# A change to a kernel

A Trainium2 kernel in raw Bass. Each change is traced through the code before it is run; then its result is given, and at the end why.

## The inputs

From the reference program:

~~~python
kernel_name = 'mk_adj_resnorm_d2_adj_r2_05a495'
~~~

The reference program's inputs, by name, type and shape:

~~~text
x: float32 [64, 128, 128]
adj: float32 [128, 128]
L0_gnn_Wg0: float32 [128, 128]
L0_gnn_bg0: float32 [128]
L0_gnn_Wg1: float32 [128, 128]
L0_gnn_bg1: float32 [128]
L0_gnn_Wih: float32 [4, 512, 128]
L0_gnn_Whh: float32 [4, 512, 128]
L0_gnn_bih: float32 [4, 512]
L0_gnn_bhh: float32 [4, 512]
L1_gnn_W1: float32 [256, 128]
L1_gnn_b1: float32 [256]
L1_gnn_g1: float32 [256]
L1_gnn_be1: float32 [256]
L1_gnn_W2: float32 [128, 256]
L1_gnn_b2: float32 [128]
L1_gnn_g2: float32 [128]
L1_gnn_be2: float32 [128]
~~~

## The kernel

This version passes the check below. Parts that the changes do not touch are left out, as marked.

~~~python
import concourse.bass as bass
from concourse import mybir
from concourse.alu_op_type import AluOpType as ALU
from contextlib import ExitStack
F32 = mybir.dt.float32
F32R = mybir.dt.float32r
ACT = mybir.ActivationFunctionType
AX = mybir.AxisListType
B, T, D = 64, 128, 128
HID = 256
HALVES = HID // D
GATES = 4
I, F, G, O = range(GATES)
SKIPS = 4
NB = 4
COLS = NB * T
SLOTS = 2
CHUNKS = B // NB
EPS = 1e-5
FUNCS = {I: ACT.Sigmoid, F: ACT.Sigmoid, G: ACT.Tanh, O: ACT.Sigmoid}
ROW_BIH, ROW_BHH = 0, SKIPS * GATES
ROW_BG0 = 2 * SKIPS * GATES
ROW_B1 = ROW_BG0 + 1
ROW_G1 = ROW_B1 + HALVES
ROW_BE1 = ROW_G1 + HALVES
ROW_B2 = ROW_BE1 + HALVES
ROW_G2 = ROW_B2 + 1
ROW_BE2 = ROW_G2 + 1
NROWS = ROW_BE2 + 1
def lstm_plan(p):
    windows = T // p
    per_chunk = 8 if windows % 16 == 0 else 7
    return per_chunk, windows // (per_chunk * SLOTS)
def gates_of(step):
    return [I, G, O] if step == 0 else [I, G, F, O]
def need(engine, counter, value):
    if not (isinstance(value, int) and value <= 0):
        engine.wait_ge(counter, value)
def at_chunk(j, stage):
    c = j - stage
    return None if isinstance(c, int) and not 0 <= c < CHUNKS else c
def pipelined(engine, lag, unroll, iteration):
    first = -(-(lag + SLOTS) // unroll) * unroll
    for j in range(first):
        iteration(j, j % unroll)
    with engine.Fori(first, CHUNKS - unroll + 1, unroll) as j:
        for n in range(unroll):
            iteration(j + n, n)
    for j in range(CHUNKS, CHUNKS + lag):
        iteration(j, j % unroll)
def build(nc, x, adj, Wg0, bg0, Wg1, bg1, Wih, Whh, bih, bhh, W1, b1, g1, be1, W2, b2, g2, be2, out):
    x_v = x.rearrange("b t d -> t b d")
    out_v = out.rearrange("b t d -> t b d")
    kept = ExitStack()
    with kept:
        def sb(name, shape, dt=F32, where=kept):
            return where.enter_context(nc.sbuf_tensor(name, shape, dt))
        def sem(name):
            return kept.enter_context(nc.semaphore(name))
# ... lines 60 to 63 left out
        w1T = sb("w1T", [128, HALVES, D])
# ... lines 65 to 67 left out
        bank = [kept.enter_context(nc.psum_tensor(f"bank{n}", [128, COLS], F32)) for n in range(8)]
# ... lines 69 to 78 left out
def first_gnn(nc, sb, sem, mem, bank, x_v, adj, Wg0, bg0, Wg1, bg1, Wih, Whh, bih, bhh, W1, b1, g1, be1,
              W2, b2, g2, be2, H_hi, H_lo, ident, a_hatT, w1T, w2T, cols, gate_bias, w_hi, w_lo):
    AGG, H1, Z2, H2, CELL = 0, 1, 2, 3, 5
    P1_GATES = gates_of(0)
    NG = len(P1_GATES)
    def tile(name, shape, dt=F32):
        return sb(name, shape, dt, mem)
# ... lines 86 to 94 left out
    bg1_row = tile("bg1_row", [1, D])
    bg1_all = tile("bg1_all", [128, 1, D])
    ones = tile("ones", [128, 128])
    agg_bias = tile("agg_bias", [128, 1, T])
    rows = tile("rows", [NROWS, D])
    w1_nat = tile("w1_nat", [128, HALVES, D])
    w2_nat = tile("w2_nat", [128, HALVES, D])
    GROUPS = [(0, 0)] + [(p, k) for p in range(1, SKIPS) for k in range(2)]
    w_nat = [tile(f"w_nat{n}", [128, GATES, D]) for n in range(len(GROUPS))]
    xs = [tile(f"xs{k}", [128, NB, D]) for k in range(SLOTS)]
    agg = tile("agg", [128, COLS])
    pre1 = tile("pre1", [128, NB, T])
    h1 = tile("h1", [128, NB, T])
    z2 = tile("z2", [128, NB, D])
# ... lines 109 to 115 left out
    h2_bank, z2_bank, h1_bank, agg_bank, spare = bank[NG:NG + 5]
    adj_in, wg_in, small_in, rows_in = sem("adj_in"), sem("wg_in"), sem("small_in"), sem("rows_in")
    w_in = [sem(f"w_in{n}") for n in range(len(GROUPS))]
# ... lines 119 to 126 left out
    root_out = sem("root_out")
    x_in = [sem(f"x_in{k}") for k in range(SLOTS)]
    agg_made, agg_out = sem("agg_made"), sem("agg_out")
    pre1_made, pre1_out = sem("pre1_made"), sem("pre1_out")
    h1_out = sem("h1_out")
    z2_made, z2_out = sem("z2_made"), sem("z2_out")
    h2_made, h2_hi_out, h2_lo_out = sem("h2_made"), sem("h2_hi_out"), sem("h2_lo_out")
    gates_made, gates_out = sem("p1_gates_made"), sem("p1_gates_out")
    cell_made, tanh_out = sem("p1_cell_made"), sem("p1_tanh_out")
    state_made, state_hi_out = sem("p1_state_made"), sem("p1_state_hi_out")
    P_ADJ, P_ROWS, P_W, P_HAT, P_LSTM = 1, 2, 3, 4, 5
    LATE = {CHUNKS + k: (1 + 2 * k, 2 + 2 * k) for k in range(len(GROUPS) // 2)}
    def group_bank(n):
        return agg_bank if n and n % 2 == 0 else spare
    def by_gate(ap):
        return ap.rearrange("p (g d) -> p g d", g=GATES)
    with nc.Block() as block:
        @block.sync
        def _(sp):
            sp.dma_start(adj_sb[:, :], adj).then_inc(adj_in, 16)
            for k in range(SLOTS):
                sp.dma_start(xs[k][:, :, :], x_v[:, k * NB:(k + 1) * NB, :]).then_inc(x_in[k], 16)
            sp.dma_start(wg0[:, :], Wg0).then_inc(wg_in, 16)
            sp.dma_start(wg1[:, :], Wg1).then_inc(wg_in, 16)
            sp.dma_start(bg1_row[:, :], bg1.rearrange("(o d) -> o d", o=1)).then_inc(wg_in, 16)
            sp.dma_start(w1_nat[:, :, :], W1.rearrange("(n h) d -> h n d", n=HALVES)).then_inc(small_in, 16)
            sp.dma_start(w2_nat[:, :, :], W2.rearrange("o (n h) -> o n h", n=HALVES)).then_inc(small_in, 16)
            with sp.Fori(SLOTS, CHUNKS - SLOTS + 1, SLOTS) as c:
                for k in range(SLOTS):
                    sp.wait_ge(agg_made, c + (k - SLOTS + 1))
                    sp.dma_start(xs[k][:, :, :], x_v[:, bass.ds((c + k) * NB, NB), :]).then_inc(x_in[k], 16)
        @block.gpsimd
        def _(pool):
            nc.gpsimd.memset(ident[:, :], 0.0).then_inc(ident_zero, 1)
            nc.gpsimd.memset(ones[:, :], 1.0).then_inc(ones_made, 1)
            pool.wait_ge(ident_zero, 1)
            nc.gpsimd.affine_select(out=ident[:, :], in_=ident[:, :], compare_op=ALU.not_equal, fill=1.0, base=0,
                                    pattern=[[-1, 128]], channel_multiplier=1).then_inc(ident_made, 1)
        @block.tensor
        def _(pe):
            def weight_group(n):
                pe.wait_ge(w_in[n], 16)
                need(pe, prep_lo, n - 1)
                for g in range(GATES):
                    last = nc.tensor.transpose(group_bank(n)[:, g * D:(g + 1) * D], w_nat[n][:, g, :], ident[:, :])
                last.then_inc(prep_made, 1)
            def early(j):
                if j == 0:
                    pe.wait_ge(rows_in, 16 * 9)
                    nc.tensor.transpose(bank[1][:, 0:NROWS], rows[:, :], ident[0:NROWS, 0:NROWS])
                    pe.wait_ge(act_prep, 1)
                    nc.tensor.matmul(bank[1][:, 128:256], ones[:, :], adjT[:, :], start=True, stop=True).then_inc(prep_made, 1)
                if j == 1:
                    pe.wait_ge(small_in, 32)
                    for n in range(HALVES):
                        nc.tensor.transpose(bank[2][:, n * D:(n + 1) * D], w1_nat[:, n, :], ident[:, :])
                    for n in range(HALVES):
                        last = nc.tensor.transpose(bank[2][:, (2 + n) * D:(3 + n) * D], w2_nat[:, n, :], ident[:, :])
                    last.then_inc(prep_made, 1)
                    pe.wait_ge(dve_prep, 7)
# ... lines 187 to 195 left out
            nc.tensor.transpose(bank[0][:, 256:384], a_norm[:, :], ident[:, :])
            pe.wait_ge(wg_in, 48)
            pe.wait_ge(ones_made, 1)
            nc.tensor.matmul(bank[0][:, 128:256], ones[0:1, :], bg1_row[:, :], start=True, stop=True).then_inc(prep_made, 1)
            pe.wait_ge(act_prep, 1)
            def iteration(j, n):
                c, k = at_chunk(j, CELL), (n - CELL) % SLOTS
                if c is not None:
                    need(pe, gates_out, c * NG)
                    pe.wait_ge(h2_lo_out, c + 1)
                    for g in P1_GATES:
                        ps = gate_bank[g][:, :]
                        nc.tensor.matmul(ps, w_hi[0][0][:, g, :], h2_hi[k][:, :], start=True, stop=False)
                        nc.tensor.matmul(ps, w_hi[0][0][:, g, :], h2_lo[k][:, :], start=False, stop=False)
                        nc.tensor.matmul(ps, w_lo[0][0][:, g, :], h2_hi[k][:, :], start=False, stop=True).then_inc(gates_made, 1)
                c = at_chunk(j, H2)
                if c is not None:
                    pe.wait_ge(z2_out, c + 1)
                    for b in range(NB):
                        last = nc.tensor.matmul(h2_bank[:, b * T:(b + 1) * T], z2[:, b, :], adjT[:, :], start=True, stop=True)
                    last.then_inc(h2_made, 1)
                c = at_chunk(j, Z2)
                if c is not None:
                    pe.wait_ge(h1_out, c + 1)
                    for b in range(NB):
                        last = nc.tensor.matmul(z2_bank[:, b * D:(b + 1) * D], h1[:, b, :], wg1[:, :], start=True, stop=True)
                    last.then_inc(z2_made, 1)
                c = at_chunk(j, H1)
                if c is not None:
                    pe.wait_ge(agg_out, c + 1)
                    nc.tensor.matmul(h1_bank[:, :], wg0[:, :], agg[:, :], start=True, stop=True).then_inc(pre1_made, 1)
                c = at_chunk(j, AGG)
                if c is not None:
                    pe.wait_ge(x_in[n % SLOTS], (c - n % SLOTS) * (16 // SLOTS) + 16)
                    for b in range(NB):
                        last = nc.tensor.matmul(agg_bank[:, b * T:(b + 1) * T], xs[n % SLOTS][:, b, :], adjT[:, :], start=True, stop=True)
                    last.then_inc(agg_made, 1)
                if isinstance(j, int):
                    early(j)
                    for n in LATE.get(j, ()):
                        weight_group(n)
            pipelined(pe, CELL, SLOTS, iteration)
        @block.scalar
        def _(act):
            for n, (p, k) in enumerate(GROUPS):
                if n == 1:
                    act.dma_start(rows[ROW_BIH:ROW_BHH, :], bih.rearrange("p (g h) -> (p g) h", g=GATES)).then_inc(rows_in, 16)
                    act.dma_start(rows[ROW_BHH:ROW_BG0, :], bhh.rearrange("p (g h) -> (p g) h", g=GATES)).then_inc(rows_in, 16)
                    for row, v, size in ((ROW_BG0, bg0, 1), (ROW_B1, b1, HALVES), (ROW_G1, g1, HALVES), (ROW_BE1, be1, HALVES),
                                         (ROW_B2, b2, 1), (ROW_G2, g2, 1), (ROW_BE2, be2, 1)):
                        act.dma_start(rows[row:row + size, :], v.rearrange("(n h) -> n h", n=size)).then_inc(rows_in, 16)
                act.dma_start(w_nat[n][:, :, :], (Wih, Whh)[k][p].rearrange("(g h) d -> h g d", g=GATES)).then_inc(w_in[n], 16)
            def weight_group(n):
                p, k = GROUPS[n]
                act.wait_ge(prep_made, P_LSTM + n)
                nc.scalar.copy(w_hi[p][k][:, :, :], by_gate(group_bank(n)[:, :])).then_inc(prep_hi, 1)
            def early(j):
                if j == 0:
                    act.wait_ge(dve_prep, 5)
                    nc.scalar.activation(degs[:, 6:7], degs[:, 4:5], ACT.Sqrt).then_inc(root_out, 1)
                if j == 1:
                    act.wait_ge(prep_made, P_W)
                    nc.scalar.copy(w1T[:, :, :], bank[2][:, 0:2 * D].rearrange("p (n d) -> p n d", n=HALVES))
                    nc.scalar.copy(w2T[:, :, :], bank[2][:, 2 * D:4 * D].rearrange("p (n d) -> p n d", n=HALVES)).then_inc(act_prep, 1)
                if j == 2:
                    weight_group(0)
            act.wait_ge(prep_made, P_ADJ)
            nc.scalar.copy(adjT[:, :], bank[0][:, 0:T]).then_inc(act_prep, 1)
            nc.scalar.copy(bg1_all[:, 0, :], bank[0][:, 128:256])
            nc.scalar.copy(a_normT[:, :], bank[0][:, 256:384]).then_inc(act_prep, 1)
            def iteration(j, n):
                lstm = at_chunk(j, CELL)
                if lstm is not None:
                    need(act, state_made, lstm)
                    for k, g in enumerate(P1_GATES):
                        act.wait_ge(gates_made, lstm * NG + (k + 1))
                        nc.scalar.activation(gate[g][:, :], gate_bank[g][:, :], FUNCS[g],
                                             bias=gate_bias[:, g:g + 1]).then_inc(gates_out, 1)
                c, k = at_chunk(j, H2), (n - H2) % SLOTS
                if c is not None:
                    act.wait_ge(h2_made, c + 1)
                    nc.scalar.activation(h2_hi[k][:, :], h2_bank[:, :], ACT.Relu).then_inc(h2_hi_out, 1)
                if lstm is not None:
                    act.wait_ge(cell_made, lstm + 1)
                    nc.scalar.activation(cell_tanh[:, :], cell[:, :], ACT.Tanh).then_inc(tanh_out, 1)
                c = at_chunk(j, H1)
                if c is not None:
                    act.wait_ge(pre1_out, c + 1)
                    nc.scalar.activation(h1[:, :, :], pre1[:, :, :], ACT.Relu).then_inc(h1_out, 1)
                c = at_chunk(j, AGG)
                if c is not None:
                    act.wait_ge(agg_made, c + 1)
                    nc.scalar.copy(agg[:, :], agg_bank[:, :]).then_inc(agg_out, 1)
                if isinstance(j, int):
                    early(j)
                    for n in LATE.get(j, ()):
                        weight_group(n)
            pipelined(act, CELL, SLOTS, iteration)
        @block.vector
        def _(dve):
            done = [0]
            def step(ins):
                done[0] += 1
                ins.then_inc(dve_prep, 1)
                dve.wait_ge(dve_prep, done[0])
            def weight_group(n):
                p, k = GROUPS[n]
                dve.wait_ge(prep_hi, n + 1)
                nc.vector.tensor_tensor(w_lo[p][k][:, :, :], by_gate(group_bank(n)[:, :]), w_hi[p][k][:, :, :].bitcast(F32),
                                        ALU.subtract).then_inc(prep_lo, 1)
            def early(j):
                if j == 0:
# ... lines 308 to 312 left out
                    nc.vector.tensor_tensor(gate_bias[:, :], cols[:, ROW_BIH:ROW_BHH], cols[:, ROW_BHH:ROW_BG0], ALU.add)
                    nc.vector.tensor_scalar(agg_bias[:, 0, :], bank[1][:, 128:256], cols[:, ROW_BG0:ROW_BG0 + 1], None,
                                            ALU.mult).then_inc(bias_made, 1)
                    dve.wait_ge(bias_made, 1)
# ... lines 317 to 322 left out
            dve.wait_ge(ident_made, 1)
            step(nc.vector.tensor_tensor(a_norm[:, :], adj_sb[:, :], ident[:, :], ALU.add))
            step(nc.vector.tensor_tensor(a_diag[:, :], a_norm[:, :], ident[:, :], ALU.mult))
            nc.vector.reduce_sum(degs[:, 0:1], a_norm[:, :], AX.X)
            nc.vector.reduce_sum(degs[:, 2:3], a_diag[:, :], AX.X)
            dve.wait_ge(act_prep, 2)
            step(nc.vector.reduce_sum(degs[:, 1:2], a_normT[:, :], AX.X))
            step(nc.vector.tensor_tensor(degs[:, 3:4], degs[:, 0:1], degs[:, 1:2], ALU.add))
            step(nc.vector.tensor_tensor(degs[:, 4:5], degs[:, 3:4], degs[:, 2:3], ALU.subtract))
            def iteration(j, n):
                lstm = at_chunk(j, CELL)
                if lstm is not None:
                    dve.wait_ge(gates_out, lstm * NG + 2)
                    nc.vector.tensor_tensor(cell[:, :], gate[I][:, :], gate[G][:, :], ALU.mult).then_inc(cell_made, 1)
                c, k = at_chunk(j, H2), (n - H2) % SLOTS
                if c is not None:
                    dve.wait_ge(h2_hi_out, c + 1)
                    nc.vector.scalar_tensor_tensor(out=h2_lo[k][:, :], in0=h2_bank[:, :], scalar=0.0, in1=h2_hi[k][:, :].bitcast(F32),
                                                   op0=ALU.max, op1=ALU.subtract).then_inc(h2_lo_out, 1)
                if lstm is not None:
                    dve.wait_ge(gates_out, lstm * NG + 3)
                    dve.wait_ge(tanh_out, lstm + 1)
                    nc.vector.tensor_tensor(state[:, :], gate[O][:, :], cell_tanh[:, :], ALU.mult).then_inc(state_made, 1)
                c = at_chunk(j, Z2)
                if c is not None:
                    dve.wait_ge(z2_made, c + 1)
                    nc.vector.tensor_tensor(z2[:, :, :], z2_bank[:, :].rearrange("p (b t) -> p b t", b=NB),
                                            bg1_all[:, :, :].to_broadcast([128, NB, D]), ALU.add).then_inc(z2_out, 1)
                c = at_chunk(j, H1)
                if c is not None:
                    dve.wait_ge(pre1_made, c + 1)
                    need(dve, h1_out, c)
                    nc.vector.tensor_tensor(pre1[:, :, :], h1_bank[:, :].rearrange("p (b t) -> p b t", b=NB),
                                            agg_bias[:, :, :].to_broadcast([128, NB, T]), ALU.add).then_inc(pre1_out, 1)
                if lstm is not None:
                    here = bass.ds(lstm * NB, NB)
                    by_time = state[:, :].rearrange("p (b t) -> p t b", b=NB)
                    dve.wait_ge(state_made, lstm + 1)
                    nc.vector.tensor_copy(H_hi[:, :, here], by_time).then_inc(state_hi_out, 1)
                    dve.wait_ge(state_hi_out, lstm + 1)
                    nc.vector.tensor_tensor(H_lo[:, :, here], by_time, H_hi[:, :, here].bitcast(F32), ALU.subtract)
                if isinstance(j, int):
                    early(j)
# ... lines 366 to 368 left out
def lstms(nc, sb, sem, mem, bank, H_hi, H_lo, gate_bias, w_hi, w_lo):
    act_sb = [[sb(f"gate{x}{g}", [128, COLS], F32, mem) for g in range(GATES)] for x in range(SLOTS)]
    cell = [sb(f"cell{x}", [128, COLS], F32, mem) for x in range(SLOTS)]
    cell_in = [sb(f"cell_in{x}", [128, COLS], F32, mem) for x in range(SLOTS)]
    cell_tanh = [sb(f"cell_tanh{x}", [128, COLS], F32, mem) for x in range(SLOTS)]
    state = [sb(f"state{x}", [128, COLS], F32, mem) for x in range(SLOTS)]
    state_hi = [sb(f"state_hi{x}", [128, COLS], F32R, mem) for x in range(SLOTS)]
    state_lo = [sb(f"state_lo{x}", [128, COLS], F32R, mem) for x in range(SLOTS)]
    gates_made = [sem(f"gates_made{x}") for x in range(SLOTS)]
    gates_out = [sem(f"gates_out{x}") for x in range(SLOTS)]
    cell_made = [sem(f"cell_made{x}") for x in range(SLOTS)]
    tanh_out = [sem(f"tanh_out{x}") for x in range(SLOTS)]
    state_out = [sem(f"state_out{x}") for x in range(SLOTS)]
# ... lines 382 to 384 left out
    START = 2
# ... lines 386 to 392 left out
    def positions(buf, i, p, per_chunk, x, step):
        first = i * (SLOTS * per_chunk) + x * per_chunk
        grouped = buf[:, 0:T // p * p, :].rearrange("d (w s) b -> d w s b", s=p)
        return grouped[:, bass.ds(first, per_chunk), step, :]
    def earlier(i, p):
        covered, read = (SLOTS * lstm_plan(q)[0] * q for q in (p - 1, p))
        return i * (read // covered) + -(-read // covered)
    with nc.Block() as block:
        @block.gpsimd
        def _(pool):
            for counters in (gates_made, gates_out, cell_made, tanh_out, state_out, forgot, split):
                for x in range(SLOTS):
                    pool.sem_inc(counters[x], START)
        @block.tensor
        def _(pe):
            for p, per_chunk, iters, at, per in plan:
                n = per_chunk * B
                with pe.Fori(0, iters) as i:
                    if p > 2:
                        _, _, _, at0, per0 = plan[p - 3]
                        for y in range(SLOTS):
                            pe.wait_ge(state_out[y], earlier(i, p) * per0["steps"] + at0["steps"])
                    gate_no = 0
                    for step in range(p):
                        gates = gates_of(step)
                        for x in range(SLOTS):
                            pe.wait_ge(gates_out[x], i * per["gates"] + (at["gates"] + gate_no))
                            in_hi = positions(H_hi, i, p, per_chunk, x, step)
                            in_lo = positions(H_lo, i, p, per_chunk, x, step)
                            for g in gates:
                                ps = bank[x * GATES + g][:, 0:n]
                                nc.tensor.matmul(ps, w_hi[p - 1][0][:, g, :], in_hi, start=True, stop=False)
                                nc.tensor.matmul(ps, w_hi[p - 1][0][:, g, :], in_lo, start=False, stop=False)
                                last = nc.tensor.matmul(ps, w_lo[p - 1][0][:, g, :], in_hi, start=False, stop=step == 0)
                                if step == 0:
                                    last.then_inc(gates_made[x], 1)
                        if step > 0:
                            for x in range(SLOTS):
                                pe.wait_ge(state_out[x], i * per["steps"] + (at["steps"] + step))
                                for g in gates:
                                    ps = bank[x * GATES + g][:, 0:n]
                                    nc.tensor.matmul(ps, w_hi[p - 1][1][:, g, :], state_hi[x][:, 0:n], start=False, stop=False)
                                    nc.tensor.matmul(ps, w_hi[p - 1][1][:, g, :], state_lo[x][:, 0:n], start=False, stop=False)
                                    nc.tensor.matmul(ps, w_lo[p - 1][1][:, g, :], state_hi[x][:, 0:n],
                                                     start=False, stop=True).then_inc(gates_made[x], 1)
                        gate_no += len(gates)
        @block.scalar
        def _(act):
            for p, per_chunk, iters, at, per in plan:
                n = per_chunk * B
                def gate_functions(i, x, step, gate_no, which):
                    for k in which:
                        g, j = gates_of(step)[k], (p - 1) * GATES + gates_of(step)[k]
                        act.wait_ge(gates_made[x], i * per["gates"] + (at["gates"] + gate_no + k + 1))
                        nc.scalar.activation(act_sb[x][g][:, 0:n], bank[x * GATES + g][:, 0:n], FUNCS[g],
                                             bias=gate_bias[:, j:j + 1]).then_inc(gates_out[x], 1)
                def tanh_of_cell(i, x, step):
                    act.wait_ge(cell_made[x], i * per["steps"] + (at["steps"] + step + 1))
                    nc.scalar.activation(cell_tanh[x][:, 0:n], cell[x][:, 0:n], ACT.Tanh).then_inc(tanh_out[x], 1)
                with act.Fori(0, iters) as i:
                    gate_no = 0
                    for step in range(p):
                        count = len(gates_of(step))
                        for x in range(SLOTS):
                            if step == 0:
                                act.wait_ge(split[x], i * (2 * per["steps"]) + (2 * (at["steps"] - START) + START - 1))
                            gate_functions(i, x, step, gate_no, range(2))
                            if x > 0:
                                tanh_of_cell(i, x - 1, step)
                            gate_functions(i, x, step, gate_no, range(2, count))
                        tanh_of_cell(i, SLOTS - 1, step)
                        gate_no += count
        @block.vector
        def _(dve):
            base_forgot = START
            for p, per_chunk, iters, at, per in plan:
                n = per_chunk * B
                per_forgot = 2 * (p - 1)
                def cell_input(i, x, step, gate_no):
                    gate = act_sb[x]
                    dve.wait_ge(gates_out[x], i * per["gates"] + (at["gates"] + gate_no + 2))
                    target, counter = (cell[x], cell_made[x]) if step == 0 else (cell_in[x], forgot[x])
                    nc.vector.tensor_tensor(target[:, 0:n], gate[I][:, 0:n], gate[G][:, 0:n], ALU.mult).then_inc(counter, 1)
                def cell_update(i, x, step, gate_no):
                    gate = act_sb[x]
                    dve.wait_ge(gates_out[x], i * per["gates"] + (at["gates"] + gate_no + 3))
                    nc.vector.tensor_tensor(cell[x][:, 0:n], gate[F][:, 0:n], cell[x][:, 0:n], ALU.mult).then_inc(forgot[x], 1)
                    dve.wait_ge(forgot[x], i * per_forgot + (base_forgot + 2 * step))
                    nc.vector.tensor_tensor(cell[x][:, 0:n], cell[x][:, 0:n], cell_in[x][:, 0:n], ALU.add).then_inc(cell_made[x], 1)
                def new_state(i, x, step, gate_no):
                    dve.wait_ge(gates_out[x], i * per["gates"] + (at["gates"] + gate_no + len(gates_of(step))))
                    dve.wait_ge(tanh_out[x], i * per["steps"] + (at["steps"] + step + 1))
                    nc.vector.tensor_tensor(state[x][:, 0:n], act_sb[x][O][:, 0:n], cell_tanh[x][:, 0:n],
                                            ALU.mult).then_inc(split[x], 1)
                def split_state(i, x, step):
                    if step == p - 1:
                        to_hi = positions(H_hi, i, p, per_chunk, x, step)
                        to_lo = positions(H_lo, i, p, per_chunk, x, step)
                        st = state[x][:, 0:n].rearrange("p (w b) -> p w b", b=B)
                    else:
                        to_hi, to_lo, st = state_hi[x][:, 0:n], state_lo[x][:, 0:n], state[x][:, 0:n]
                    done = i * (2 * per["steps"]) + 2 * (at["steps"] - START + step) + START
                    dve.wait_ge(split[x], done + 1)
                    nc.vector.tensor_copy(to_hi, st).then_inc(split[x], 1)
                    dve.wait_ge(split[x], done + 2)
                    nc.vector.tensor_tensor(to_lo, st, to_hi.bitcast(F32), ALU.subtract).then_inc(state_out[x], 1)
                with dve.Fori(0, iters) as i:
                    gate_no = 0
                    for step in range(p):
                        for x in range(SLOTS):
                            cell_input(i, x, step, gate_no)
                            if x > 0:
                                new_state(i, x - 1, step, gate_no)
                            if step > 0:
                                cell_update(i, x, step, gate_no)
                            if x > 0:
                                split_state(i, x - 1, step)
                        new_state(i, SLOTS - 1, step, gate_no)
                        split_state(i, SLOTS - 1, step)
                        gate_no += len(gates_of(step))
                base_forgot += iters * per_forgot
def second_gnn(nc, sb, sem, mem, bank, x_v, out_v, H_hi, H_lo, ident, a_hatT, w1T, w2T, cols):
# ... lines 515 to 517 left out
    RING = 4
# ... lines 519 to 521 left out
    normed = [sb(f"normed{k}", [128, NB, D]) for k in range(RING)]
    hh = [sb(f"hh{k}", [128, HALVES, COLS]) for k in range(SLOTS)]
    agg = [hh[k][:, 0, :] for k in range(SLOTS)]
# ... lines 525 to 541 left out
    eps_made, bn_root, bn_step, bn1_done, bn2_done = (sem(n) for n in ("eps_made", "bn_root", "bn_step", "bn1_done", "bn2_done"))
    hsum_out, hT_made, res_out = (sem(n) for n in ("hsum_out", "hT_made", "res_out"))
    x1_kept = [sem(f"x1_kept{k}") for k in range(SLOTS)]
    st_out, sums_out, sqdiff_out, var_out, root_out, rstd_out, shift_out, part_a, part_b = (
        sem(n) for n in ("st_out", "sums_out", "sqdiff_out", "var_out", "ln_root_out", "rstd_out", "shift_out", "part_a", "part_b"))
    agg_made, agg_out, hid_made, hid_out, bst_out = (sem(n) for n in ("agg2_made", "agg2_out", "hid_made", "hid_out", "bst_out"))
    hh_out, o_made, o_out, ost_out = (sem(n) for n in ("hh_out", "o_made", "o_out", "ost_out"))
    diags_made, shift_all_made, shift_all_out, plus_out, mix_made = (
        sem(n) for n in ("diags_made", "shift_all_made", "shift_all_out", "plus_out", "mix_made"))
    TURN, LN, LN_END, AGG, HIDDEN, STATS = range(6)
    MIX, START, END_DVE, END_ACT = range(4)
    def ln_stats(dve, c, past, k, rows):
        for b in range(NB):
            last = nc.vector.bn_stats(st[k][:, b, :], rows(b))
        last.then_inc(st_out, 1)
    def ln_sums(dve, c, past, k):
        dve.wait_ge(st_out, c + (past + 1))
        nc.vector.tensor_tensor(sums[k][:, :, :], st[k][:, :, 1:3], st[k][:, :, 4:6], ALU.add)
        nc.vector.tensor_tensor(diff[k][:, :, 0], st[k][:, :, 1], st[k][:, :, 4], ALU.subtract).then_inc(sums_out, 1)
    def ln_mean(dve, c, past, k):
# ... lines 562 to 565 left out
    def ln_var(dve, c, past, k):
        dve.wait_ge(sqdiff_out, c + (past + 1))
        nc.vector.tensor_tensor(var_sum[k][:, :, 0], sqdiff[k][:, :, 0], sums[k][:, :, 1], ALU.add).then_inc(var_out, 1)
    def ln_root(act, c, past, k):
        act.wait_ge(var_out, c + (past + 1))
        nc.scalar.activation(root[k][:, :, 0], var_sum[k][:, :, 0], ACT.Sqrt, bias=eps[:, 0:1], scale=1.0 / D).then_inc(root_out, 1)
    def ln_rstd(dve, c, past, k):
        dve.wait_ge(root_out, c + (past + 1))
        nc.vector.reciprocal(rstd[k][:, :, 0], root[k][:, :, 0]).then_inc(rstd_out, 1)
    def ln_shift(dve, c, past, k):
        dve.wait_ge(rstd_out, c + (past + 1))
        nc.vector.scalar_tensor_tensor(out=shift_row[k][:, :, 0], in0=mean[k][:, :, 0], scalar=-1.0, in1=rstd[k][:, :, 0],
                                       op0=ALU.mult, op1=ALU.mult).then_inc(shift_out, 1)
    def ln_by_act(act, c, past, k, rows, target, batches):
        act.wait_ge(shift_out, c + (past + 1))
        for b in batches:
            last = nc.scalar.activation(target[:, b, :], rows(b), ACT.Identity, bias=shift_row[k][:, b, :],
                                        scale=rstd[k][:, b, :])
        last.then_inc(part_a, 1)
    def ln_by_dve(k, rows, target, batches):
        for b in batches:
            last = nc.vector.tensor_scalar(target[:, b, :], rows(b), mean[k][:, b, 0:1], rstd[k][:, b, 0:1],
                                           ALU.subtract, ALU.mult)
        last.then_inc(part_b, 1)
    def res_rows(k):
        return lambda b: res[k][:, b, :]
    def mix_bank(ring):
        return bank[RING + ring]
    def mix_rows(ring):
        return lambda b: mix_bank(ring)[:, b * D:(b + 1) * D]
    ACT1, DVE1 = range(0, 3), range(3, NB)
# ... lines 597 to 610 left out
    def columns(c):
        return bass.ds(c * COLS, COLS)
    def batches_of(c):
        return bass.ds(c * NB, NB)
    with nc.Block() as block:
        @block.sync
        def _(sp):
            def keep(c, k):
                sp.wait_ge(part_a, c + 1)
                sp.wait_ge(part_b, c + 1)
                sp.dma_start(x1[:, batches_of(c), :], normed[k][:, :, :]).then_inc(x1_kept[k], 16)
            for k in range(SLOTS):
                sp.dma_start(xr[k][:, :, :], x_v[:, k * NB:(k + 1) * NB, :]).then_inc(xr_in[k], 16)
            with sp.Fori(SLOTS, CHUNKS - SLOTS + 1, SLOTS) as c:
                for k in range(SLOTS):
                    sp.wait_ge(res_out, c + (k - SLOTS + 1))
                    sp.dma_start(xr[k][:, :, :], x_v[:, batches_of(c + k), :]).then_inc(xr_in[k], 16)
                    keep(c + (k - SLOTS), k)
            for c in range(CHUNKS - SLOTS, CHUNKS):
                keep(c, c % SLOTS)
            with sp.Fori(0, CHUNKS - RING + 1, RING) as c:
                for k in range(RING):
                    sp.wait_ge(part_a, c + (CHUNKS + k + 1))
                    sp.wait_ge(part_b, c + (CHUNKS + k + 1))
                    sp.dma_start(out_v[:, batches_of(c + k), :], normed[k][:, :, :]).then_inc(stored[k], 16)
            for k in range(RING):
                sp.wait_ge(stored[k], 16 * (CHUNKS // RING) + 16)
        @block.gpsimd
        def _(pool):
            for k in range(RING):
                pool.sem_inc(stored[k], 16)
            nc.gpsimd.memset(eps[:, :], EPS).then_inc(eps_made, 1)
            nc.gpsimd.memset(ones[:, :], 1.0).then_inc(ones_made, 1)
            def sum_parts(c, n):
                k = n % SLOTS
                need(pool, hT_made, c + (1 - SLOTS))
                nc.gpsimd.tensor_tensor(h_sum[k][:, :, :].rearrange("p b t -> p t b"), H_hi[:, :, batches_of(c)].bitcast(F32),
                                        H_lo[:, :, batches_of(c)].bitcast(F32), ALU.add).then_inc(hsum_out, 1)
            def plus_shift(c, n):
                k = n % SLOTS
                need(pool, mix_made, c + (1 - SLOTS))
                nc.gpsimd.tensor_tensor(x1_plus[k][:, :, :], x1[:, batches_of(c), :],
                                        shift_all[:, :, :].to_broadcast([128, NB, D]), ALU.add).then_inc(plus_out, 1)
            pipelined(pool, 0, SLOTS, sum_parts)
            pool.wait_ge(hT_made, CHUNKS)
            for k in range(SLOTS):
                pool.wait_ge(x1_kept[k], 16 * (CHUNKS // SLOTS))
            pool.wait_ge(shift_all_out, 1)
            pipelined(pool, 0, SLOTS, plus_shift)
        @block.tensor
        def _(pe):
            def first_pass(j, n):
                c, k = at_chunk(j, AGG), (n - AGG) % SLOTS
                if c is not None:
                    pe.wait_ge(part_a, c + 1)
                    pe.wait_ge(part_b, c + 1)
                    need(pe, agg_out, c + (1 - SLOTS))
                    for b in range(NB):
                        last = nc.tensor.matmul(bank[2 + k][:, b * T:(b + 1) * T], normed[k][:, b, :], a_hatT[:, :], start=True, stop=True)
                    last.then_inc(agg_made, 1)
                c, k = at_chunk(j, HIDDEN), (n - HIDDEN) % SLOTS
                if c is not None:
                    pe.wait_ge(agg_out, c + 1)
                    need(pe, hid_out, c + (1 - SLOTS))
                    for h in range(HALVES):
                        last = nc.tensor.matmul(bank[4 + 2 * k + h][:, :], w1T[:, h, :], agg[k], start=True, stop=True)
                    last.then_inc(hid_made, 1)
                c, k = at_chunk(j, TURN), (n - TURN) % SLOTS
                if c is not None:
                    pe.wait_ge(hsum_out, c + 1)
                    need(pe, res_out, c + (1 - SLOTS))
                    for b in range(NB):
                        last = nc.tensor.transpose(bank[k][:, b * D:(b + 1) * D], h_sum[k][:, b, :], ident[:, :])
                    last.then_inc(hT_made, 1)
            def second_pass(c, n):
                k = n % SLOTS
                pe.wait_ge(hh_out, c + 1)
                need(pe, o_out, c + (1 - SLOTS))
                for h in range(HALVES):
                    last = nc.tensor.matmul(bank[k][:, :], w2T[:, h, :], hh[k][:, h, :], start=h == 0, stop=h == HALVES - 1)
                last.then_inc(o_made, 1)
            def third_pass(c):
                ring, k = c % RING, c % SLOTS
                need(pe, part_a, c + (CHUNKS + 1 - RING))
                need(pe, part_b, c + (CHUNKS + 1 - RING))
                for b in range(NB):
                    nc.tensor.matmul(mix_rows(ring)(b), o_all[:, c * COLS + b * T:c * COLS + (b + 1) * T], diag_scale[:, :], start=b == 0, stop=False)
                pe.wait_ge(plus_out, c + 1)
                nc.tensor.matmul(mix_bank(ring)[:, :], ident[:, :], x1_plus[k][:, :, :].rearrange("p b d -> p (b d)"),
                                 start=False, stop=True).then_inc(mix_made, 1)
            pipelined(pe, HIDDEN, SLOTS, first_pass)
            pipelined(pe, 0, SLOTS, second_pass)
            pe.wait_ge(ones_made, 1)
            pe.wait_ge(diags_made, 1)
            nc.tensor.matmul(bank[2][:, 0:D], ones[:, :], diag_shift[:, :], start=True, stop=True).then_inc(shift_all_made, 1)
            for c in range(CHUNKS):
                third_pass(c)
        @block.scalar
        def _(act):
            act.wait_ge(eps_made, 1)
            nc.scalar.activation(warm[:, :], eps[:, :], ACT.Sqrt)
            def first_pass(j, n):
                c, k = at_chunk(j, AGG), (n - AGG) % SLOTS
                if c is not None:
                    act.wait_ge(agg_made, c + 1)
                    nc.scalar.copy(agg[k], bank[2 + k][:, :]).then_inc(agg_out, 1)
                c, k = at_chunk(j, LN_END), (n - LN_END) % SLOTS
                if c is not None:
                    ln_by_act(act, c, 0, k, res_rows(k), normed[k], ACT1)
                c, k = at_chunk(j, LN), (n - LN) % SLOTS
                if c is not None:
                    ln_root(act, c, 0, k)
                c, k = at_chunk(j, HIDDEN), (n - HIDDEN) % SLOTS
                if c is not None:
                    act.wait_ge(hid_made, c + 1)
                    for h in range(HALVES):
                        last = nc.scalar.activation(hid[h][:, columns(c)], bank[4 + 2 * k + h][:, :],
                                                    ACT.Identity, bias=cols[:, ROW_B1 + h:ROW_B1 + h + 1])
                    last.then_inc(hid_out, 1)
            def second_pass(c, n):
                k = n % SLOTS
                need(act, o_made, c + (1 - SLOTS))
                for h in range(HALVES):
                    last = nc.scalar.activation(hh[k][:, h, :], hid[h][:, columns(c)],
                                                ACT.Relu, bias=shift[:, h, :], scale=scale[:, h, :])
                last.then_inc(hh_out, 1)
            def third_pass(j, n):
                c, ring = at_chunk(j, END_ACT), (n - END_ACT) % RING
                if c is not None:
                    act.wait_ge(part_b, c + (CHUNKS + 1))
                    ln_by_act(act, c, CHUNKS, ring, mix_rows(ring), normed[ring], ACT3)
                c, ring = at_chunk(j, START), (n - START) % RING
                if c is not None:
                    ln_root(act, c, CHUNKS, ring)
            pipelined(act, HIDDEN, SLOTS, first_pass)
            act.wait_ge(bn_step, 1)
            nc.scalar.activation(broot[:, 0:2, 0], bmv[:, 0:2, 1], ACT.Sqrt, bias=eps[:, 0:1]).then_inc(bn_root, 1)
            act.wait_ge(bn1_done, 1)
            pipelined(act, 0, SLOTS, second_pass)
            act.wait_ge(bn_step, 5)
            nc.scalar.activation(broot[:, 2:3, 0], bmv[:, 2:3, 1], ACT.Sqrt, bias=eps[:, 0:1]).then_inc(bn_root, 1)
            act.wait_ge(shift_all_made, 1)
            nc.scalar.copy(shift_all[:, 0, :], bank[2][:, 0:D]).then_inc(shift_all_out, 1)
            pipelined(act, END_ACT, RING, third_pass)
        @block.vector
        def _(dve):
            def first_pass(j, n):
                start, k = at_chunk(j, LN), (n - LN) % SLOTS
                end, e = at_chunk(j, LN_END), (n - LN_END) % SLOTS
                stats = at_chunk(j, STATS)
                def hidden_stats(h):
                    if stats is not None:
                        ins = nc.vector.bn_stats(bst[h][:, bass.ds(stats, 1), :].rearrange("p c s -> p (c s)"), hid[h][:, columns(stats)])
                        if h == HALVES - 1:
                            ins.then_inc(bst_out, 1)
                if stats is not None:
                    dve.wait_ge(hid_out, stats + 1)
                hidden_stats(0)
                if end is not None:
                    need(dve, x1_kept[e], (end - e) * (16 // SLOTS))
                    need(dve, agg_made, end + (1 - SLOTS))
                    ln_rstd(dve, end, 0, e)
                if start is not None:
                    dve.wait_ge(hT_made, start + 1)
                    dve.wait_ge(xr_in[k], (start - k) * (16 // SLOTS) + 16)
                    need(dve, part_a, start + (1 - SLOTS))
                    nc.vector.tensor_tensor(res[k][:, :, :], bank[k][:, :].rearrange("p (b d) -> p b d", b=NB),
                                            xr[k][:, :, :], ALU.add).then_inc(res_out, 1)
                if end is not None:
                    ln_shift(dve, end, 0, e)
                    ln_by_dve(e, res_rows(e), normed[e], DVE1)
                if start is not None:
                    dve.wait_ge(res_out, start + 1)
                    ln_stats(dve, start, 0, k, res_rows(k))
                    ln_sums(dve, start, 0, k)
                hidden_stats(1)
                if start is not None:
                    ln_mean(dve, start, 0, k)
                    ln_var(dve, start, 0, k)
            def second_pass(c, n):
                k = n % SLOTS
                dve.wait_ge(o_made, c + 1)
                nc.vector.tensor_scalar(o_all[:, columns(c)], bank[k][:, :], cols[:, ROW_B2:ROW_B2 + 1], None, ALU.add).then_inc(o_out, 1)
                dve.wait_ge(o_out, c + 1)
                nc.vector.bn_stats(bst[2][:, bass.ds(c, 1), :].rearrange("p c s -> p (c s)"), o_all[:, columns(c)]).then_inc(ost_out, 1)
# ... lines 796 to 826 left out
_INS = ["x", "adj", "L0_gnn_Wg0", "L0_gnn_bg0", "L0_gnn_Wg1", "L0_gnn_bg1", "L0_gnn_Wih", "L0_gnn_Whh", "L0_gnn_bih",
        "L0_gnn_bhh", "L1_gnn_W1", "L1_gnn_b1", "L1_gnn_g1", "L1_gnn_be1", "L1_gnn_W2", "L1_gnn_b2", "L1_gnn_g2",
        "L1_gnn_be2"]
def kernel(**inputs):
# ... lines 831 to 836 left out
    for name in _INS:
        a = _np.ascontiguousarray(inputs[name])
        arrays[f"in_{name}_dram"] = a
        args.append(nc.dram_tensor(f"in_{name}_dram", a.shape, _mybir.dt.from_np(a.dtype), kind="ExternalInput").ap())
    args.append(nc.dram_tensor("out_dram", (B, T, D), _mybir.dt.float32, kind="ExternalOutput").ap())
# ... lines 842 to 845 left out
~~~

## The check

Each version is built for the chip and then run in the instruction-level simulator with its race detector on. The run must end, and the outputs must be finite and agree with the reference within bounds. A version can fail by a data race, a semaphore race, a deadlock, NaN or inf, wrong values, a read of memory that it has not written, or a refusal by the build. The simulator fills memory that was never written with NaN and refuses most reads of bytes that still belong to an earlier tile.

## Change 1, to the kernel above

~~~diff
--- before.py
+++ after.py
@@ -140,17 +140,21 @@
         return agg_bank if n and n % 2 == 0 else spare
     def by_gate(ap):
         return ap.rearrange("p (g d) -> p g d", g=GATES)
+    def load_lstm_weights(engine, n):
+        p, k = GROUPS[n]
+        engine.dma_start(w_nat[n][:, :, :], (Wih, Whh)[k][p].rearrange("(g h) d -> h g d", g=GATES)).then_inc(w_in[n], 16)
     with nc.Block() as block:
         @block.sync
         def _(sp):
+            def load_x(k):
+                sp.dma_start(xs[k][:, :, :], x_v[:, k * NB:(k + 1) * NB, :]).then_inc(x_in[k], 16)
             sp.dma_start(adj_sb[:, :], adj).then_inc(adj_in, 16)
-            for k in range(SLOTS):
-                sp.dma_start(xs[k][:, :, :], x_v[:, k * NB:(k + 1) * NB, :]).then_inc(x_in[k], 16)
+            load_x(0)
+            sp.dma_start(bg1_row[:, :], bg1.rearrange("(o d) -> o d", o=1)).then_inc(wg_in, 16)
             sp.dma_start(wg0[:, :], Wg0).then_inc(wg_in, 16)
             sp.dma_start(wg1[:, :], Wg1).then_inc(wg_in, 16)
-            sp.dma_start(bg1_row[:, :], bg1.rearrange("(o d) -> o d", o=1)).then_inc(wg_in, 16)
-            sp.dma_start(w1_nat[:, :, :], W1.rearrange("(n h) d -> h n d", n=HALVES)).then_inc(small_in, 16)
-            sp.dma_start(w2_nat[:, :, :], W2.rearrange("o (n h) -> o n h", n=HALVES)).then_inc(small_in, 16)
+            load_x(1)
+            load_lstm_weights(sp, 0)
             with sp.Fori(SLOTS, CHUNKS - SLOTS + 1, SLOTS) as c:
                 for k in range(SLOTS):
                     sp.wait_ge(agg_made, c + (k - SLOTS + 1))
@@ -162,6 +166,15 @@
             pool.wait_ge(ident_zero, 1)
             nc.gpsimd.affine_select(out=ident[:, :], in_=ident[:, :], compare_op=ALU.not_equal, fill=1.0, base=0,
                                     pattern=[[-1, 128]], channel_multiplier=1).then_inc(ident_made, 1)
+            pool.dma_start(rows[ROW_BIH:ROW_BHH, :], bih.rearrange("p (g h) -> (p g) h", g=GATES)).then_inc(rows_in, 16)
+            pool.dma_start(rows[ROW_BHH:ROW_BG0, :], bhh.rearrange("p (g h) -> (p g) h", g=GATES)).then_inc(rows_in, 16)
+            for row, v, size in ((ROW_BG0, bg0, 1), (ROW_B1, b1, HALVES), (ROW_G1, g1, HALVES), (ROW_BE1, be1, HALVES),
+                                 (ROW_B2, b2, 1), (ROW_G2, g2, 1), (ROW_BE2, be2, 1)):
+                pool.dma_start(rows[row:row + size, :], v.rearrange("(n h) -> n h", n=size)).then_inc(rows_in, 16)
+            pool.dma_start(w1_nat[:, :, :], W1.rearrange("(n h) d -> h n d", n=HALVES)).then_inc(small_in, 16)
+            pool.dma_start(w2_nat[:, :, :], W2.rearrange("o (n h) -> o n h", n=HALVES)).then_inc(small_in, 16)
+            for n in range(1, len(GROUPS)):
+                load_lstm_weights(pool, n)
         @block.tensor
         def _(pe):
             def weight_group(n):
@@ -211,6 +224,7 @@
                 c = at_chunk(j, H2)
                 if c is not None:
                     pe.wait_ge(z2_out, c + 1)
+                    need(pe, h2_lo_out, c)
                     for b in range(NB):
                         last = nc.tensor.matmul(h2_bank[:, b * T:(b + 1) * T], z2[:, b, :], adjT[:, :], start=True, stop=True)
                     last.then_inc(h2_made, 1)
@@ -237,14 +251,6 @@
             pipelined(pe, CELL, SLOTS, iteration)
         @block.scalar
         def _(act):
-            for n, (p, k) in enumerate(GROUPS):
-                if n == 1:
-                    act.dma_start(rows[ROW_BIH:ROW_BHH, :], bih.rearrange("p (g h) -> (p g) h", g=GATES)).then_inc(rows_in, 16)
-                    act.dma_start(rows[ROW_BHH:ROW_BG0, :], bhh.rearrange("p (g h) -> (p g) h", g=GATES)).then_inc(rows_in, 16)
-                    for row, v, size in ((ROW_BG0, bg0, 1), (ROW_B1, b1, HALVES), (ROW_G1, g1, HALVES), (ROW_BE1, be1, HALVES),
-                                         (ROW_B2, b2, 1), (ROW_G2, g2, 1), (ROW_BE2, be2, 1)):
-                        act.dma_start(rows[row:row + size, :], v.rearrange("(n h) -> n h", n=size)).then_inc(rows_in, 16)
-                act.dma_start(w_nat[n][:, :, :], (Wih, Whh)[k][p].rearrange("(g h) d -> h g d", g=GATES)).then_inc(w_in[n], 16)
             def weight_group(n):
                 p, k = GROUPS[n]
                 act.wait_ge(prep_made, P_LSTM + n)
@@ -275,13 +281,13 @@
                 if c is not None:
                     act.wait_ge(h2_made, c + 1)
                     nc.scalar.activation(h2_hi[k][:, :], h2_bank[:, :], ACT.Relu).then_inc(h2_hi_out, 1)
+                c = at_chunk(j, H1)
+                if c is not None:
+                    act.wait_ge(pre1_out, c + 1)
+                    nc.scalar.activation(h1[:, :, :], pre1[:, :, :], ACT.Relu).then_inc(h1_out, 1)
                 if lstm is not None:
                     act.wait_ge(cell_made, lstm + 1)
                     nc.scalar.activation(cell_tanh[:, :], cell[:, :], ACT.Tanh).then_inc(tanh_out, 1)
-                c = at_chunk(j, H1)
-                if c is not None:
-                    act.wait_ge(pre1_out, c + 1)
-                    nc.scalar.activation(h1[:, :, :], pre1[:, :, :], ACT.Relu).then_inc(h1_out, 1)
                 c = at_chunk(j, AGG)
                 if c is not None:
                     act.wait_ge(agg_made, c + 1)
@@ -334,6 +340,17 @@
                 if lstm is not None:
                     dve.wait_ge(gates_out, lstm * NG + 2)
                     nc.vector.tensor_tensor(cell[:, :], gate[I][:, :], gate[G][:, :], ALU.mult).then_inc(cell_made, 1)
+                c = at_chunk(j, H1)
+                if c is not None:
+                    dve.wait_ge(pre1_made, c + 1)
+                    need(dve, h1_out, c)
+                    nc.vector.tensor_tensor(pre1[:, :, :], h1_bank[:, :].rearrange("p (b t) -> p b t", b=NB),
+                                            agg_bias[:, :, :].to_broadcast([128, NB, T]), ALU.add).then_inc(pre1_out, 1)
+                c = at_chunk(j, Z2)
+                if c is not None:
+                    dve.wait_ge(z2_made, c + 1)
+                    nc.vector.tensor_tensor(z2[:, :, :], z2_bank[:, :].rearrange("p (b t) -> p b t", b=NB),
+                                            bg1_all[:, :, :].to_broadcast([128, NB, D]), ALU.add).then_inc(z2_out, 1)
                 c, k = at_chunk(j, H2), (n - H2) % SLOTS
                 if c is not None:
                     dve.wait_ge(h2_hi_out, c + 1)
@@ -343,17 +360,6 @@
                     dve.wait_ge(gates_out, lstm * NG + 3)
                     dve.wait_ge(tanh_out, lstm + 1)
                     nc.vector.tensor_tensor(state[:, :], gate[O][:, :], cell_tanh[:, :], ALU.mult).then_inc(state_made, 1)
-                c = at_chunk(j, Z2)
-                if c is not None:
-                    dve.wait_ge(z2_made, c + 1)
-                    nc.vector.tensor_tensor(z2[:, :, :], z2_bank[:, :].rearrange("p (b t) -> p b t", b=NB),
-                                            bg1_all[:, :, :].to_broadcast([128, NB, D]), ALU.add).then_inc(z2_out, 1)
-                c = at_chunk(j, H1)
-                if c is not None:
-                    dve.wait_ge(pre1_made, c + 1)
-                    need(dve, h1_out, c)
-                    nc.vector.tensor_tensor(pre1[:, :, :], h1_bank[:, :].rearrange("p (b t) -> p b t", b=NB),
-                                            agg_bias[:, :, :].to_broadcast([128, NB, T]), ALU.add).then_inc(pre1_out, 1)
                 if lstm is not None:
                     here = bass.ds(lstm * NB, NB)
                     by_time = state[:, :].rearrange("p (b t) -> p t b", b=NB)
@@ -548,7 +554,7 @@
     hh_out, o_made, o_out, ost_out = (sem(n) for n in ("hh_out", "o_made", "o_out", "ost_out"))
     diags_made, shift_all_made, shift_all_out, plus_out, mix_made = (
         sem(n) for n in ("diags_made", "shift_all_made", "shift_all_out", "plus_out", "mix_made"))
-    TURN, LN, LN_END, AGG, HIDDEN, STATS = range(6)
+    TURN, LN, LN_END, AGG, HIDDEN, STATS = 0, 1, 2, 3, 5, 7
     MIX, START, END_DVE, END_ACT = range(4)
     def ln_stats(dve, c, past, k, rows):
         for b in range(NB):
@@ -660,6 +666,13 @@
         @block.tensor
         def _(pe):
             def first_pass(j, n):
+                c, k = at_chunk(j, HIDDEN), (n - HIDDEN) % SLOTS
+                if c is not None:
+                    pe.wait_ge(agg_out, c + 1)
+                    need(pe, hid_out, c + (1 - SLOTS))
+                    for h in range(HALVES):
+                        last = nc.tensor.matmul(bank[4 + 2 * k + h][:, :], w1T[:, h, :], agg[k], start=True, stop=True)
+                    last.then_inc(hid_made, 1)
                 c, k = at_chunk(j, AGG), (n - AGG) % SLOTS
                 if c is not None:
                     pe.wait_ge(part_a, c + 1)
@@ -668,13 +681,6 @@
                     for b in range(NB):
                         last = nc.tensor.matmul(bank[2 + k][:, b * T:(b + 1) * T], normed[k][:, b, :], a_hatT[:, :], start=True, stop=True)
                     last.then_inc(agg_made, 1)
-                c, k = at_chunk(j, HIDDEN), (n - HIDDEN) % SLOTS
-                if c is not None:
-                    pe.wait_ge(agg_out, c + 1)
-                    need(pe, hid_out, c + (1 - SLOTS))
-                    for h in range(HALVES):
-                        last = nc.tensor.matmul(bank[4 + 2 * k + h][:, :], w1T[:, h, :], agg[k], start=True, stop=True)
-                    last.then_inc(hid_made, 1)
                 c, k = at_chunk(j, TURN), (n - TURN) % SLOTS
                 if c is not None:
                     pe.wait_ge(hsum_out, c + 1)
@@ -710,16 +716,6 @@
             act.wait_ge(eps_made, 1)
             nc.scalar.activation(warm[:, :], eps[:, :], ACT.Sqrt)
             def first_pass(j, n):
-                c, k = at_chunk(j, AGG), (n - AGG) % SLOTS
-                if c is not None:
-                    act.wait_ge(agg_made, c + 1)
-                    nc.scalar.copy(agg[k], bank[2 + k][:, :]).then_inc(agg_out, 1)
-                c, k = at_chunk(j, LN_END), (n - LN_END) % SLOTS
-                if c is not None:
-                    ln_by_act(act, c, 0, k, res_rows(k), normed[k], ACT1)
-                c, k = at_chunk(j, LN), (n - LN) % SLOTS
-                if c is not None:
-                    ln_root(act, c, 0, k)
                 c, k = at_chunk(j, HIDDEN), (n - HIDDEN) % SLOTS
                 if c is not None:
                     act.wait_ge(hid_made, c + 1)
@@ -727,6 +723,16 @@
                         last = nc.scalar.activation(hid[h][:, columns(c)], bank[4 + 2 * k + h][:, :],
                                                     ACT.Identity, bias=cols[:, ROW_B1 + h:ROW_B1 + h + 1])
                     last.then_inc(hid_out, 1)
+                c, k = at_chunk(j, LN_END), (n - LN_END) % SLOTS
+                if c is not None:
+                    ln_by_act(act, c, 0, k, res_rows(k), normed[k], ACT1)
+                c, k = at_chunk(j, AGG), (n - AGG) % SLOTS
+                if c is not None:
+                    act.wait_ge(agg_made, c + 1)
+                    nc.scalar.copy(agg[k], bank[2 + k][:, :]).then_inc(agg_out, 1)
+                c, k = at_chunk(j, LN), (n - LN) % SLOTS
+                if c is not None:
+                    ln_root(act, c, 0, k)
             def second_pass(c, n):
                 k = n % SLOTS
                 need(act, o_made, c + (1 - SLOTS))
~~~

### Trace

1. Hunks in order.
   - First block helpers and sync: `load_lstm_weights`; the `xs[1]` load moves later, `bg1_row` earlier; `w1_nat`/`w2_nat` leave sync; group 0 weights join it (`w_in[0]`).
   - Pool: gains nine `rows` DMAs (`rows_in`), `w1_nat`/`w2_nat` (`small_in`) and groups 1 to 6 (`w_in[n]`).
   - PE: adds `need(pe, h2_lo_out, c)` before the writes of `h2_bank`.
   - Scalar: loses its DMAs; `h1` Relu moves ahead of the cell tanh.
   - Vector: `pre1`, then `z2`, move ahead of `h2_lo` and `state`.
   - Second GNN: stages become 0, 1, 2, 3, 5, 7.
   - PE there: HIDDEN goes before AGG.
   - Scalar there: order becomes HIDDEN, LN_END, AGG, LN.

2. DMA counts. `wg_in` still gets three increments of 16 and its printed wait is 48. `rows_in` gets 2 + 7 = 9, waited as `16 * 9`. `small_in` gets 32, waited as 32. Each `w_in[n]` gets one 16, with n = 0 on sync and 1..6 on pool. All these waits are for the full total, so arrival order among the sharing DMAs cannot satisfy one early. `x_in[1]` still has one load in flight, and the reload of `xs[k]` waits on `agg_made`. The destinations have no earlier writer in the printed code.

3. Pool as issuer. The DMAs are plain, same dtype, DRAM to SBUF, without transpose. The Trainium skill's DMA page makes transpose the case that must avoid this queue; these are plain copies. One weight group has 128 x 4 = 512 runs of 512 bytes, six groups 3072. Descriptors are 16 B and the ring region has 16 KiB on each of 16 partitions per side, so the amount is modest. The pool's DMAs wait for nothing that depends on later pool work. PE reads `rows`, `w1_nat`, `w2_nat` and `w_nat[n]` after those semaphores.

4. First GNN bank reuse after the vector reorder (AGG 0, H1 1, Z2 2, H2 3, CELL 5).
   - `h2_bank`: formerly `z2_out` came after `h2_lo` in the vector's stream. Now `z2` of chunk j-3 is made at vector trip j-1 before that trip's `h2_lo` of chunk j-4. Can PE overwrite `h2_bank` while it is being read? The new wait asks `h2_lo_out >= c`: at j=4, c=1, value 1, meaning chunk 0's `h2_lo` has finished; that one waited `h2_hi_out`, so scalar's read has finished too. Middle trip j=10: c=7, value 7, chunk 6 done. Last H2 at j=18: c=15, value 15. This line holds the bank.
   - `z2_bank`: PE Z2 of chunk j-2 follows PE H2's wait for `z2_out` of chunk j-3 in the same trip.
   - `h1_bank`: PE H1 of chunk j-1 follows Z2's wait for `h1_out` of chunk j-2, and that Relu waited `pre1_out` of chunk j-2.
   - `agg_bank`: H1's wait for `agg_out` of chunk j-1 precedes AGG of chunk j.

5. SBUF reuse in the same block.
   - `z2`: vector overwrites at trip j after `z2_made` of chunk j-2, and PE's read of chunk j-3 is earlier in PE's order; the Trainium skill's TensorE page says matmuls start and end in program order.
   - `h1`: scalar writes chunk j-1 after `pre1_out`, which needs `pre1_made` of chunk j-1, issued by PE after it read chunk j-2.
   - `pre1`: `need(dve, h1_out, c)` travelled with the block.
   - `h2_hi[k]`/`h2_lo[k]`: CELL reads chunk j-5 before the H2 matmul whose `h2_made` lets scalar write chunk j-3 in that slot.
   - `cell` and `cell_tanh`: the earlier `tanh_out` and `state_made` waits are kept.
   - `agg_bias` is ready at `early(0)` through `bias_made`, and H1 starts at j=1. `bg1_all` precedes the `a_normT` copy whose `act_prep` is 2, and vector waits for 2.

6. Could the new orders lock up? Scalar trip j: gates, `h2_hi`, `h1` (needs `pre1` of the same trip), tanh (needs `cell`), agg. Vector trip j: `cell` (two gates), `pre1`, `z2`, `h2_lo` (needs `h2_hi`), `state` (needs tanh). Scalar's `h1` waits on `pre1`, which now stands before `h2_lo` and needs only PE's H1 and scalar's previous `h1`. Scalar's tanh wants `cell`, first in the vector trip. PE trip j uses only vector and scalar results of j-1 or earlier, the new wait included. At j=5 the chain is PE gates, scalar gates, vector `cell`, `pre1`, scalar `h1`, tanh, vector `state`; it drains. The late trips 16 to 18 keep the weight groups at the end of each trip on PE and scalar; vector's call is in left-out lines.

7. Late groups: group 2 uses `agg_bank` at j=16. PE H1 at j=16 has waited `agg_out` 16, so scalar has read chunk 15. Later groups keep `need(pe, prep_lo, n - 1)`.

8. Second GNN, new stages. With lag 5 the printed prologue is 8 trips, loop 8..14 by 2, tail to j=20: HIDDEN reaches chunk 15. Slots use `(n - HIDDEN) % 2`, and chunk j-5 has that parity. For vector, lag 7 would give 10 prologue trips and a tail to j=22, with STATS chunk 15; the call that passes the lag is in left-out lines and is not judged.

9. `agg[k]` reuse. Scalar AGG writes chunk j-3; PE HIDDEN reads chunk j-5, the same slot, now in the same trip. At j=5: PE HIDDEN reads chunk 0 from `agg[0]`, then AGG of chunk 2 raises `agg_made` to 3. Scalar waits `agg_made >= 3` before copying chunk 2 into `agg[0]`. PE's order HIDDEN before AGG settles it; scalar has also passed `hid_made >= 1`. At j=18, chunk 13 is read and then chunk 15 written, alike.

10. Other buffers there. `bank[2+k]`: `need(pe, agg_out, c - 1)` covers chunk c-2. `bank[4+2k+h]`: `hid_out` covers chunk c-2. `normed[e]`: vector needs `agg_made` for chunk end-2 and `x1_kept`, then raises `shift_out`, which scalar awaits. `res[k]` is held by `part_a` for chunk start-2. `root[k]`: scalar's `var_out` wait comes after vector's read at the previous trip. `hid` has every chunk's own columns, so later STATS is harmless to it.

11. Lockup there? PE trip j needs `agg_out` of chunk j-5 (scalar j-2), `part_a`/`part_b` of chunk j-3 (trip j-1) and `res_out` of chunk j-2 (vector j-1). Scalar trip j needs PE j and vector j. Vector trip j needs `hid_out` of chunk j-7 (scalar j-2), `root_out` of chunk j-2 (scalar j-1), `agg_made` of chunk j-4 (PE j-1). Nothing on vector j awaits scalar j, so the graph is acyclic. Sync's `keep` of chunk end-2 needs only finished work.

12. Phase change: second-pass writes of `hh` overlay `agg`. Scalar has waited `hid_made` 16 by its last HIDDEN, so PE has finished reading both slots.

13. Weighing. No fault survives. The riskiest access is the PE write of `h2_bank` now that `z2_out` no longer implies the older reads are over, and `need(pe, h2_lo_out, c)` closes it; next is `agg[k]`, closed by HIDDEN preceding AGG on PE. The residue is the unseen vector lag. The forecast is a pass.

Verdict before the run: it passes the check (chance of passing: 90 in 100).

### Result

The version passed the check.

## Why change 1 passed

A near version failed with a data race:

~~~text
PsumBankConflict: PSUM bank conflict (core 0): PE WRITE(bank3) and the earlier DVE READ(bank3) both use PSUM bank 3, partitions 0-31, and nothing orders them: the earlier instruction is DVE instruction #20 and engine PE is only synchronized with DVE instructions through #19.
[cut]
~~~

From that version to this one (the hunks that bear on the fault; 3 others are left out):

~~~diff
--- before.py
+++ after.py
@@ -212,4 +225,5 @@
                 if c is not None:
                     pe.wait_ge(z2_out, c + 1)
+                    need(pe, h2_lo_out, c)
                     for b in range(NB):
                         last = nc.tensor.matmul(h2_bank[:, b * T:(b + 1) * T], z2[:, b, :], adjT[:, :], start=True, stop=True)
~~~

The weakest place is `h2_bank`, which is `bank[3]`, since `NG` is 3 in `bank[NG:NG + 5]`. The change moves vector's `z2` add ahead of its `h2_lo` instruction. Before, `pe.wait_ge(z2_out, c + 1)` also implied that the previous chunk's `h2_lo` had finished reading the bank, because that read stood earlier in vector's trip. After the move it implies only what precedes `z2`.

`need(pe, h2_lo_out, c)` restores the order. At j=4, c=1, it waits for 1, chunk 0's `h2_lo`. That instruction waited on `h2_hi_out`, so scalar's read of the bank is over as well.

The near version has the reordered vector stream without this line. Its message names a PE write of bank3 against DVE instruction #20's read, with PE synchronized only through #19. Likely #19 is a `z2` add and #20 the `h2_lo` right after it, the pair at vector trip 3 that PE meets at j=4.

The rule comes from the message and agrees with the PSUM skill page: two engines on one bank and quadrant must be ordered, and unordered overlap raises an error on the chip. The other hunks between the versions move DMAs and leave this order alone.

The trace in hindsight. The forecast was right. Step 4 decided it: it saw that `z2_out` for chunk j-3 now precedes `h2_lo` of chunk j-4 in the same vector trip, and closed that with the new wait at values 1, 7 and 15, which recount correctly. Step 8 and step 13 left the lag passed to vector's `pipelined` call unjudged, and step 6 leaned in part on left-out lines; the pass settles both for the simulator only.

To carry over. When a reorder on one engine moves an instruction whose semaphore another engine awaits, list the reads that the wait used to cover by position and check that each PSUM bank's next writer still waits for its last reader.
